# A change to a kernel

A Trainium2 kernel in raw Bass. Each change is traced through the code before it is run; then its result is given, and at the end why.

## The inputs

The reference program's inputs, by name, type and shape:

~~~text
x: float32 [3125, 128]
src: int32 [103125]
dst: int32 [103125]
L0_gnn_Wl1: float32 [128, 128]
L0_gnn_bl1: float32 [128]
L0_gnn_Wr1: float32 [128, 128]
L0_gnn_Wl2: float32 [128, 128]
L0_gnn_bl2: float32 [128]
L0_gnn_Wr2: float32 [128, 128]
L1_gnn_W_self: float32 [128, 128]
L1_gnn_b_self: float32 [128]
L1_gnn_W_neigh: float32 [128, 128]
L1_gnn_b_neigh: float32 [128]
L2_gnn_W_neigh1: float32 [128, 128]
L2_gnn_W_self1: float32 [128, 128]
L2_gnn_b_self1: float32 [128]
L2_gnn_W_neigh2: float32 [128, 128]
L2_gnn_W_self2: float32 [128, 128]
L2_gnn_b_self2: float32 [128]
L2_gnn_W_neigh3: float32 [128, 128]
L2_gnn_W_self3: float32 [128, 128]
L2_gnn_b_self3: float32 [128]
L3_gnn_Wq: float32 [128, 128]
L3_gnn_bq: float32 [128]
L3_gnn_Wk: float32 [128, 128]
L3_gnn_bk: float32 [128]
L3_gnn_Wv: float32 [128, 128]
L3_gnn_bv: float32 [128]
L3_gnn_Wo: float32 [128, 128]
L3_gnn_bo: float32 [128]
L3_gnn_gamma1: float32 [128]
L3_gnn_beta1: float32 [128]
L3_gnn_gamma2: float32 [128]
L3_gnn_beta2: float32 [128]
~~~

## The kernel

This version passes the check below. Parts that the changes do not touch are left out, as marked.

~~~python
from contextlib import ExitStack
import concourse.bass as bass
from concourse import mybir
F32 = mybir.dt.float32
BF16 = mybir.dt.bfloat16
I32 = mybir.dt.int32
ALU = mybir.AluOpType
ACT = mybir.ActivationFunctionType
AX = mybir.AxisListType
ENG = mybir.EngineType
P = 128
N = 3125
E = 103125
D = 128
H = 8
DH = D // H
NT = -(-N // P)
NP = NT * P
NA = 3136
# ... lines 20 to 22 left out
UB = 8
GB = 4
TB = -(-(-(-E // P)) // (2 * UB))
# ... lines 26 to 34 stand in the diff
NS = -(-E // (GC * P)) - SKIP
LASTBASE = N - P
LOWEST = 0.006737946999085467
QW = 42
QE = 8 * P
QN = GE // QE
# ... lines 41 to 52 left out
YW = PARTS * D
# ... lines 54 to 58 left out
LAG = {0: (0, 1, 0, 2), 1: (0, 1, 0, 3), 2: (1, 2, 3, 3), 3: (1, 2, 0, 2), 4: (0, 0, 0, 1), 5: (0, 0, 0, 1), 6: (0, 1, 0, 1)}
# ... lines 60 to 75 left out
    def value(self, scale=1):
        return self.c * scale if self.k is None else self.k * (self.m * scale) + self.c * scale
    def slot(self, n=2):
        return self.c % n
# ... lines 80 to 91 left out
class Chain:
    def __init__(self, engine, sem):
        self.engine, self.sem, self.steps, self.turned = engine, sem, 0, 0
    def start(self, ins):
        ins.then_inc(self.sem, 1)
        self.steps += 1
        return self.steps
    def wait(self, number):
        self.engine.wait_ge(self.sem, self.turned + number)
    def settle(self):
        self.engine.wait_ge(self.sem, self.turned + self.steps)
    def step(self, ins):
        self.start(ins)
        self.settle()
# ... lines 106 to 113 left out
def over_tiles(chain, step, lag, peeled=PEELED):
    for dt in range(peeled):
        before = chain.steps
# ... lines 117 to 123 left out
def over_tiles_ending(chain, step, lag, peeled=PEELED):
    for dt in range(peeled):
        before = chain.steps
# ... lines 127 to 146 left out
def program(nc, t):
    with ExitStack() as ctx:
# ... lines 149 to 162 left out
        v.ident = ctx.enter_context(nc.sbuf_tensor("ident", [P, P], F32))
# ... lines 164 to 171 left out
        counts = ctx.enter_context(nc.sbuf_tensor("counts", [P, NT * NA + D], BF16))
        v.query_stack = counts[:, STACK_AT * NA:NT * NA].rearrange("p (h n) -> p h n", n=NA)[:, :, 0:DN]
# ... lines 174 to 182 left out
class Room:
    def __init__(self, whole, start=0):
        self.whole, self.at = whole, start
    def take(self, name, shape, dt=F32):
        size = 1
        for n in shape[1:]:
            size *= n
        units = size * (1 if dt == BF16 else 2)
        piece = self.whole[0:shape[0], self.at:self.at + units]
        self.at += units + -units % 16
        assert self.at <= NT * NA + D, name
        piece = piece if dt == BF16 else piece.bitcast(dt)
        names = "abcd"[:len(shape) - 1]
        return piece.rearrange(f"p ({' '.join(names)}) -> p {' '.join(names)}", **dict(zip(names[1:], shape[2:])))
def phase(nc, stack, tag="", clear=False):
    handles = []
    def sb(name, shape, dt=F32):
        return stack.enter_context(nc.sbuf_tensor(name + tag, shape, dt))
    def ps(name, n):
        return [stack.enter_context(nc.psum_tensor(f"{name}{i}{tag}", [P, 512], F32)) for i in range(n)]
    def sem(name):
        if not clear:
            return stack.enter_context(nc.semaphore(name + tag))
# ... lines 206 to 213 left out
def build_counts(nc, t, v, counts):
    SB = 2 * GB
    KW = NT * WP
    MID = KW // 2
# ... lines 218 to 262 left out
        place = iota_b[:, MID:MID + P]
# ... lines 264 to 464 left out
            def step(g):
                two_squares(g + 1)
                one_hot(g)
                other_squares(g + 1)
# ... lines 469 to 500 left out
def dense_layers(nc, t, v, counts, by_edge=False):
    RING = 4
    with ExitStack() as ctx:
# ... lines 504 to 520 left out
        bias = [sb("bias_even", [P, 2 * D]), sb("bias_odd", [P, D])]
        inv = sb("inv_count", [P, NT])
        one = sb("one_f", [P, 1])
        root = sb("root", [P, 1])
# ... lines 525 to 536 left out
        stat = sb("stat", [P, RING, 24])
        z_bank, t_bank, d_bank = ps("z_bank", AHEAD), ps("t_bank", 2), ps("d_bank", 2)
        BN, MV, SS, FAC, CNT, SS2, NRM, CLIP, MAXN, RMAX, LOG1, LOG2, RSTD, NB, VE = (
            slice(0, 6), slice(6, 8), 8, 9, 10, 11, 12, 13, 14, 15, 16, 17, 18, 19, 20)
# ... lines 541 to 615 left out
            def store(p, dt):
                n = nth(ALL, p, dt)
                if p < 6:
                    (n + 1).count(sp, s_ready, held)
                    sp.dma_start(rows(v.s[p % 2], dt), s_out[:, n.slot(), 0:D]).then_inc(s_st[n.slot()], 16)
                else:
                    (dt + 1).count(sp, qkv_ready, held)
                    sp.dma_start(rows(v.kv, dt), qkv[:, dt.slot(), 0:2 * D]).then_inc(s_st[n.slot()], 16)
                    if by_edge:
                        sp.dma_start(rows(v.q_table, dt), qkv[:, dt.slot(), 2 * D:3 * D]).then_inc(q_st[dt.slot()], 16)
# ... lines 626 to 670 left out
                def step(dt):
                    first = dt.k is None and dt.c == 0
                    if not (p == 0 and dt.k is None and dt.c < 2):
                        load_next(p, dt)
                    if p and first:
                        sp.wait_ge(d_done, NT * p)
                        sp.wait_ge(s_ready, NT * p)
                        if p < 6:
                            load_weights(p + 1)
                    stage(lambda d: store_x(p, d), dt, LAG[p][0] + 1)
                    stage(lambda d: store_h(p, d), dt, LAG[p][1] + 1)
                    stage(lambda d: store(p, d), dt, min(LAG[p][3] + 2, PEELED - 1))
                    stage(lambda d: store_queries(p, d), dt, PEELED - 1)
                    stage(lambda d: store_keys(p, d), dt, PEELED - 1)
                    if p == 6 and not by_edge and dt.k is None and dt.c == DT + PEELED:
                        load_stack()
# ... lines 687 to 768 left out
                def step(dt):
                    new_x, norm, _, last = LAG[p]
                    if p < 6:
                        stage(lambda d: self_term(p, d), dt, last + 1)
                    stage(lambda d: h_norm(p, d), dt, norm)
                    stage(lambda d: deviation(p, d), dt, new_x)
                    stage(lambda d: sum_norm(p, d), dt, 0)
                    stage(lambda d: split_turned(p, d), dt, PEELED - 2)
# ... lines 777 to 780 left out
            def transpose(p, dt):
                n = nth(ALL, p, dt)
                (n + 1).count(pe, h_ready)
                (n - 1).count(pe, hT_ready)
                if p == 6 and not by_edge and dt.k is None and 2 <= dt.c < DT + 2:
                    (dt - 1).count(pe, qT_read)
                nc.tensor.transpose(t_bank[n.slot()][:, 0:P], h[:, n.slot(), :], v.ident[:, :]).then_inc(t_done, 1)
# ... lines 788 to 881 left out
                def step(dt):
                    if p and (dt.k is not None or dt.c < NT):
                        neighbour_sum(p, dt)
                        return
                    filling = dt.k is None and NT <= dt.c and 0 < p < 6 and not by_edge
                    if filling and dt.c == NT:
                        begin(p + 1, FILL[p][0])
                    stage(lambda d: transpose(p, d), dt, TURNED[p])
                    if filling:
                        begin(p + 1, FILL[p][1])
                    stage(lambda d: products(p, d), dt, TURNED[p])
                    if filling:
                        begin(p + 1, FILL[p][2])
                    if p == 0 and not by_edge:
                        stage(source_for_first_tiles, dt, PEELED - 1)
# ... lines 897 to 899 left out
        def scalar_passes(act, passes):
# ... lines 901 to 1000 left out
            for p in passes:
                def step(dt):
                    new_x, norm, log, last = LAG[p]
# ... lines 1004 to 1020 left out
        def vector_passes(dve, passes):
# ... lines 1022 to 1114 left out
            def input_step(dt):
                last = LAG[0][3] + 1
# ... lines 1117 to 1136 left out
            for p in passes:
# ... lines 1138 to 1140 left out
                def step(dt):
# ... lines 1142 to 1144 left out
                    x, norm, log, last = LAG[p]
# ... lines 1146 to 1172 left out
def attention(nc, t, v, counts):
    RG = GS
    LEAD_OF_GATHERS = 3
    QUERIES_AHEAD = 1
    QB = 1
    THIRD, THIRD_SHIFT = 171, 9
# ... lines 1179 to 1192 stand in the diff
    with ExitStack() as ctx:
        room = Room(counts)
        holes = [Room(counts, (STACK_AT + n) * NA + DN) for n in range(H)]
        sb, ps, sem = phase(nc, ctx)
        rows_kv = room.take("rows_kv", [P, RG, GC, 2 * D])
        rel_wide = room.take("rel_wide", [P, 2, GE], BF16)
# ... lines 1199 to 1206 left out
        h1, h2 = room.take("h1", [P, D]), room.take("h2", [P, 2, D])
        n2, n2T = room.take("n2", [P, D]), room.take("n2T", [P, D])
        out_sum, res = room.take("out_sum", [P, D]), room.take("res", [P, 2, D])
        key_stack = holes[0].take("key_stack", [P, 2, H, P], BF16)
        query_stack = v.query_stack
        values = room.take("values", [P, 2, H * HS])
        values_of_heads = values.rearrange("p b (h c) -> p (b h) c", h=H)
# ... lines 1214 to 1225 stand in the diff
        rel_cols = sb("a_rel", [P, NC])
        index = sb("a_index", [P, RG, GC], I32)
        score, clipped = sb("a_score", [P, 2, GC * H]), sb("a_clipped", [P, 2, GC * H])
        first_wide = sb("a_first", [P, LEAD + NG + 4], I32)
        based = sb("a_based", [P, LEAD + NG + 4])
        shift_col = sb("a_shift_col", [P, NG])
        den = sb("a_den", [P, 2, H])
        five, thousandth = sb("a_five", [P, 1]), sb("a_thousandth", [P, 1])
        stat, tile_stat = sb("a_stat", [P, 2, 12]), sb("a_tile_stat", [P, DT, 12])
        iota = sb("a_iota", [P, P])
        eps, inv_root = sb("a_eps", [P, 1]), sb("a_inv_root", [P, 1])
        query_lane, third = sb("a_query_lane", [P, 1]), sb("a_third", [P, 1], I32)
# ... lines 1238 to 1240 left out
        gamma1, beta1 = sb("a_gamma1", [P, D]), sb("a_beta1", [P, D])
        gamma2, beta2 = sb("a_gamma2", [P, 1]), sb("a_beta2", [P, 1])
        bo, ones_row = sb("a_bo", [1, D]), sb("a_ones", [1, P])
        q_bank, (acc_bank,), (small_bank,) = ps("aq_bank", QB), ps("acc_bank", 1), ps("at_bank", 1)
        (score_bank,), value_bank = ps("score_bank", 1), ps("value_bank", 2)
        (counts_bank,) = ps("counts_bank", 1)
# ... lines 1247 to 1259 left out
        h1_ready, var1, rstd1, var2, rstd2 = (sem(f"a_{n}") for n in ("h1", "var1", "rstd1", "var2", "rstd2"))
# ... lines 1261 to 1264 left out
        blank_ready, scored, limited, powered, weighed, valued, laid = (sem(f"a_{n}") for n in ("blank", "scored", "limited", "powered", "weighed", "valued", "laid"))
        sums_ready, sums_turned = sem("a_sums"), sem("a_sums_turned")
        tiles_ld, tiles_summed, tiles_var, tiles_rstd, tiles_n2 = (sem(f"a_tiles_{n}") for n in ("ld", "summed", "var", "rstd", "n2"))
        tiles_t, tiles_n2T, tiles_c, tiles_res, tiles_st = (sem(f"a_tiles_{n}") for n in ("t", "n2T", "c", "res", "st"))
# ... lines 1269 to 1273 left out
        def group(g):
            return g.k is not None or 0 <= g.c < NG
        def tile(g):
# ... lines 1277 to 1299 stand in the diff
            return value_bank[i // 4][:, i % 4 * P:i % 4 * P + P]
        def over_steps(step, chain=None, per_turn=0):
            for i in range(PAIR):
                step(*steps_from(i))
            def turn(k):
                for i in range(PAIR):
                    step(*steps_from(PAIR + i, k))
            turns = TURNS
            if chain is None:
# ... lines 1309 to 1315 stand in the diff
            sp.dma_start(first_wide[:, :], t["group_first"][0:LEAD + NG + 4].partition_broadcast(P)).then_inc(first_ld, 16)
            def bases(pair, k=None):
                at = pair * 2 if k is None else k * 2 + pair * 2
                _, regs = nc.values_load_multi_w_load_instructions(
                    v.bases[0:1, bass.ds(at, 5)], engines=(ENG.SP,), min_val=0, max_val=LASTBASE,
                    skip_runtime_bounds_check_because="bounded above by the min, below by the node numbers")
                first = pair * 2 * QN + QN if k is None else k * (2 * QN) + (pair * 2 * QN + QN)
                _, query_regs = nc.values_load_multi_w_load_instructions(
# ... lines 1324 to 1326 left out
            def load_wide(g):
                if g.c >= 2:
                    sp.wait_ge(spread_ready, (g - 1).value(GS))
# ... lines 1330 to 1339 left out
            def load_tile(g):
# ... lines 1341 to 1344 left out
                for first in range(0, P, GATHER_PART):
                    last = min(first + GATHER_PART, P)
# ... lines 1347 to 1351 left out
            def load_h(o, base):
                (o - 1).count(sp, h1_ready, held)
                sp.dma_start(h_in[:, o.slot(), :], v.h[bass.ds(base, P), :]).then_inc(h_ld[o.slot()], 16)
            def load_x(o, base):
                (o - 1).count(sp, res_ready, held)
                sp.dma_start(x_in[:, o.slot(), :], v.x[2][bass.ds(base, P), :]).then_inc(x_ld[o.slot()], 16)
            def store(o, base):
                (o + 1).count(sp, res_ready, held)
                sp.wait_ge(out_st, (o + 1).value(16))
                sp.sem_inc(held, 1)
                sp.dma_start(t["out"][bass.ds(base, P), :], res[:, o.slot(), :]).then_inc(out_st, 16)
# ... lines 1363 to 1377 left out
            _, first_bases = nc.values_load_multi_w_load_instructions(
# ... lines 1379 to 1381 left out
            sp.dma_start(rel_cols[:, SKIP * GC:NC], v.rel_cols[:, SKIP * GC:NC]).then_inc(cols_ld, 16)
            load_tile(Num(0))
            sp.dma_start(src_cols[:, SKIP * GC:NC], t["src_cols"][:, SKIP * GC:NC]).then_inc(src_ld, 16)
# ... lines 1385 to 1388 left out
            sp.dma_start(gamma1[:, :], t["L3_gnn_gamma1"].partition_broadcast(P)).then_inc(w_ld, 16)
            sp.dma_start(beta1[:, :], t["L3_gnn_beta1"].partition_broadcast(P)).then_inc(w_ld, 16)
            sp.dma_start(gamma2[:, :], t["L3_gnn_gamma2"].rearrange("(p a) -> p a", a=1)).then_inc(w_ld, 16)
            sp.dma_start(beta2[:, :], t["L3_gnn_beta2"].rearrange("(p a) -> p a", a=1)).then_inc(w_ld, 16)
            turn(Num(1), regs, 1)
            with sp.Fori(0, TURNS) as k:
                regs = bases(1, k)
                for i in range(2):
                    turn(Num(2 + i, k, 2), regs, i)
# ... lines 1398 to 1419 stand in the diff
        def _(pool):
            def step(s, g, j):
                if sub(s):
                    (s - (RG - 2)).count(pool, index_ready, held)
                    (s - (RG - 1)).count(pool, msg_done, held)
                    (s - (LEAD_OF_GATHERS - 1)).count(pool, prod_done, held)
                    preloaded = s.k is None and s.c < RG - 1
                    for c in range(GC):
                        column = v.first_index[:, s.c * GC + c:s.c * GC + c + 1] if preloaded else index[:, j, c:c + 1]
                        nc.gpsimd.indirect_dma_start(rows_kv[:, j, c, :], None, v.kv,
                                                     bass.IndirectOffsetOnAxis(column, 0)).then_inc(gathered[j], 16)
                    if s.k is None and s.c == 0:
                        nc.gpsimd.iota(iota[:, :].bitcast(I32), [[1, P]], base=0, channel_multiplier=0).then_inc(iota_ready, 1)
                        pool.wait_ge(iota_ready, 1)
                        nc.gpsimd.tensor_copy(iota[:, :], iota[:, :].bitcast(I32)).then_inc(iota_ready, 1)
# ... lines 1435 to 1439 left out
        def _(act):
            chain = Chain(act, act_steps)
            nc.scalar.preload_act_table_set("natural_log_exp_and_others")
            def stage_index(s, j):
                nc.scalar.activation(index[:, j, :], src_cols[:, bass.ds((s + SKIP).value(GC), GC)], ACT.Copy).then_inc(index_ready, 1)
# ... lines 1445 to 1450 left out
            def one_hot(s, g, j, squared):
                (s - (PAIR - 1)).count(act, q_done)
                chain.wait(squared)
                nc.scalar.activation(node_of_edge[:, g.slot(), j * GC * P:(j + 1) * GC * P], apart[:, s.slot(), :],
                                     ACT.Relu, bias=one[:, :], scale=-1.0).then_inc(spread_ready, 1)
            act.wait_ge(lane_ready, 1)
            for i in range(GS):
                one_hot(Num(i), Num(0), i, square(Num(i), Num(0), i))
            act.wait_ge(src_ld, 16)
# ... lines 1460 to 1471 stand in the diff
                chain.step(nc.scalar.activation(stat[:, i, LOG:LOG + 1], stat[:, i, MV.start + 1:MV.stop], ACT.Ln, bias=eps[:, :]))
                nc.scalar.activation(stat[:, i, RSTD:RSTD + 1], stat[:, i, LOG:LOG + 1], ACT.Exp, scale=-0.5).then_inc(ready, 1)
# ... lines 1474 to 1477 left out
            def step(s, g, j):
# ... lines 1479 to 1482 left out
                if sub(s):
                    (s + 1).count(act, clip_done)
                    (s - 1).count(act, msg_done)
                    nc.scalar.activation(weights[:, s.slot(), :, :], clipped[:, s.slot(), :].rearrange("p (c h) -> p c h", c=GC),
                                         ACT.Exp).then_inc(weigh_done, 1)
# ... lines 1488 to 1492 left out
                now = heads(s, g, j)
# ... lines 1494 to 1504 left out
                if s.k is None and s.c == SUMS_AT:
                    act.wait_ge(valued, NT * UNITS)
                    for b in range(2):
                        nc.scalar.activation(head_sums[b], value_bank[b][:, :], ACT.Copy).then_inc(sums_ready, 1)
                if s.k is None and s.c == SUMS_AT + 1:
                    act.wait_ge(sums_turned, 1)
                    for i in range(DT):
# ... lines 1512 to 1519 stand in the diff
                    (o + 1).count(act, t_done)
                    o.count(act, c_done)
                    nc.scalar.activation(n2T[:, :], t_bank, ACT.Identity, bias=beta2[:, :], scale=gamma2[:, :]).then_inc(n2T_ready, 1)
# ... lines 1523 to 1536 left out
                def rstd_of_batch(b, nth_root):
                    act.wait_ge(tiles_var, nth_root)
                    now = tile_stat[:, of_batch(b), :]
                    chain.step(nc.scalar.activation(now[:, :, LOG:LOG + 1], now[:, :, MV.start + 1:MV.stop], ACT.Ln, bias=eps[:, :]))
                    nc.scalar.activation(now[:, :, RSTD:RSTD + 1], now[:, :, LOG:LOG + 1], ACT.Exp, scale=-0.5).then_inc(tiles_rstd, 1)
                for b in batches(s, 0):
                    rstd_of_batch(b, 1 + b)
                for b in batches(s, 1):
                    rstd_of_batch(b, 3 + b)
# ... lines 1546 to 1553 stand in the diff
        @block.tensor
        def _(pe):
            pe.wait_ge(consts, 6)
# ... lines 1557 to 1568 left out
            def value(g, h):
                u = unit(g, h)
                if h == 0:
                    if g.k is None and g.c == 0:
                        pe.wait_ge(blank_ready, 3)
                        blank = values_of_heads[:, 0:H // 2, HC:HS]
                        for b in range(2):
                            nc.tensor.matmul(value_bank[b][:, :].rearrange("p (h n) -> p h n", n=P), blank[:, 0, :], blank, start=True, stop=False)
# ... lines 1577 to 1597 stand in the diff
                    return
                if side:
                    unit(g, H).count(pe, weighed)
                    ins = nc.tensor.matmul(counts_bank[:, 0:SIDE], ident_b, tile_counts[:, g.slot(), WIDE:DN], start=True, stop=True)
                else:
                    if g.k is None and g.c == 0:
                        pe.wait_ge(blank_ready, 3)
                    tile_landed(pe, g)
                    unit(g, 0).count(pe, weighed)
                    ins = nc.tensor.matmul(counts_bank[:, 0:WIDE], ident_b, tile_counts[:, g.slot(), 0:WIDE], start=True, stop=True)
                ins.then_inc(laid, 1)
            def score(g, h):
                u = unit(g, h)
                if h == 0:
                    tile_landed(pe, g)
                u.count(pe, limited)
# ... lines 1614 to 1627 stand in the diff
                    score(g, h)
                for gv, h in heads(s2, g, j - 2):
                    value(gv, h)
                if sub(s2):
# ... lines 1632 to 1636 left out
                    (s2 + 1).count(pe, exp_done)
                    for c in range(GC):
# ... lines 1639 to 1649 stand in the diff
                last = g1.k is None and g1.c == NG - 1
                if j == (0 if last else 1) and group(g1):
# ... lines 1652 to 1655 left out
                def turn_over(o):
# ... lines 1657 to 1659 left out
                    nc.tensor.transpose(t_bank, n2[:, :], v.ident[:, :]).then_inc(t_done, 1)
# ... lines 1661 to 1671 left out
                    project(g2)
                for o in late(s, 4):
# ... lines 1674 to 1689 stand in the diff
            turn, turns = over_steps(step)
            with pe.Fori(0, turns) as k:
# ... lines 1692 to 1694 left out
        def _(dve):
# ... lines 1696 to 1700 left out
            nc.vector.memset(five[:, :], 5.0).then_inc(consts, 1)
# ... lines 1702 to 1719 left out
            def attended(o, tot):
# ... lines 1721 to 1726 left out
                nc.vector.tensor_tensor(h1[:, :], h1[:, :], h_in[:, o.slot(), :], ALU.add).then_inc(h1_ready, 1)
# ... lines 1728 to 1730 left out
                nc.vector.bn_aggr(stat[:, 0, MV], stat[:, 0, BN]).then_inc(var1, 1)
            def normed(y, x, i):
                return nc.vector.scalar_tensor_tensor(y, x, stat[:, i, MV.start:MV.start + 1],
                                                      stat[:, i, RSTD:RSTD + 1].to_broadcast([P, D]), ALU.subtract, ALU.mult)
            def refine(i):
                var, root = stat[:, i, MV.start + 1:MV.stop], stat[:, i, RSTD:RSTD + 1]
                step_ = stat[:, i, LOG:LOG + 1]
                chain.step(nc.vector.scalar_tensor_tensor(step_, var, EPS_LN, root, ALU.add, ALU.mult))
                chain.step(nc.vector.scalar_tensor_tensor(step_, step_, -0.5, root, ALU.mult, ALU.mult))
                chain.step(nc.vector.scalar_tensor_tensor(root, step_, 1.5, root, ALU.add, ALU.mult))
            def first_norm(o):
# ... lines 1742 to 1750 stand in the diff
            def second_norm(o):
                (o + 1).count(dve, rstd2)
                refine(1)
                o.count(dve, t_done)
                normed(n2[:, :], h2[:, o.slot(), :], 1).then_inc(n2_ready, 1)
            def result(o):
                (o + 1).count(dve, c_done)
                chain.step(nc.vector.scalar_tensor_tensor(out_sum[:, :], c_bank, 0.0, h2[:, o.slot(), :], ALU.max, ALU.add))
                o.landed(dve, x_ld)
# ... lines 1760 to 1771 stand in the diff
            def refine_batch(b):
                now = tile_stat[:, of_batch(b), :]
                var, root, step_ = now[:, :, MV.start + 1:MV.stop], now[:, :, RSTD:RSTD + 1], now[:, :, LOG:LOG + 1]
                chain.step(nc.vector.scalar_tensor_tensor(step_, var, EPS_LN, root, ALU.add, ALU.mult))
# ... lines 1776 to 1791 stand in the diff
                chain.settle()
                chain.step(nc.vector.tensor_tensor(h1_now, h1_now, h_all[b], ALU.add))
                moments_of_batch(h1_now, b)
# ... lines 1795 to 1818 stand in the diff
            chain.step(nc.vector.memset(upper, 5.0))
            dve.wait_ge(cols_ld, 16)
            dve.wait_ge(consts, 5)
            def step(s, g, j):
                s1 = s - 1
                if sub(s):
                    turn = (s.c // RG + 1) * 16 * GC
                    dve.wait_ge(gathered[j], turn if s.k is None else s.k * (PAIR // RG * 16 * GC) + turn)
                    (s + 1).count(dve, q_done)
                    nc.vector.tensor_tensor(prod[:, :].rearrange("p (c d) -> p c d", c=GC), q_bank[s.slot(QB)][:, :].rearrange("p (c d) -> p c d", c=GC),
                                            rows_kv[:, j, :, 0:D], ALU.mult).then_inc(prod_done, 1)
                    (s - (MR - 1)).count(dve, agg_done)
                    s.count(dve, weigh_done)
                    nc.vector.tensor_tensor(pick[:, s.slot(MR), :, :], rel_cols[:, bass.ds((s + SKIP).value(GC), GC)].unsqueeze(2).to_broadcast([P, GC, P]),
                                            places.unsqueeze(1).to_broadcast([P, GC, P]), ALU.is_equal).then_inc(pick_done, 1)
# ... lines 1834 to 1836 left out
                if sub(s1):
                    (s1 + 1).count(dve, weigh_done)
                    wide = msg[:, s1.slot(MR), :, :]
                    nc.vector.tensor_tensor(wide[:, :, 0:D].rearrange("p c (h d) -> p c h d", h=H),
                                            rows_kv[:, (j - 1) % RG, :, D:2 * D].rearrange("p c (h d) -> p c h d", h=H),
                                            weights[:, s1.slot(), :, :].unsqueeze(3).to_broadcast([P, GC, H, DH]), ALU.mult).then_inc(msg_done, 1)
                if sub(s):
                    (s + 1).count(dve, sum_done)
                    nc.vector.scalar_tensor_tensor(clipped[:, s.slot(), :], score[:, s.slot(), :], -5.0,
                                                   upper.to_broadcast([P, GC * H]), ALU.max, ALU.min).then_inc(clip_done, 1)
                for gw, h in heads(s1, g, j - 1):
                    u = unit(gw, h)
# ... lines 1849 to 1857 stand in the diff
                if j == 2 and early(g2):
                    result(g2)
# ... lines 1860 to 1878 left out
                    first_norm_batch(b)
                for b in batches(s, 2):
# ... lines 1881 to 1887 stand in the diff
    _, _, sem = phase(nc, stack, f"_ge{tag}", clear=True)
    width = 2 * D if attend else YW
# ... lines 1890 to 1899 left out
    same, before = sb("same", [P, P], dt), sb("before", [P, P])
# ... lines 1901 to 1916 left out
    with nc.Block() as block:
        @block.sync
        def _(sp):
# ... lines 1920 to 1934 left out
        def _(pool):
# ... lines 1936 to 1957 left out
        def _(act):
# ... lines 1959 to 1969 left out
        def _(pe):
# ... lines 1971 to 1979 left out
        def _(dve):
# ... lines 1981 to 1986 left out
            def chunk(k):
                at = bass.ds(k, 1)
# ... lines 1989 to 2016 left out
def sum_by_edge(nc, t, v, work, bank, table, tag):
    room = Room(work, 4 * (YW + H))
    with ExitStack() as stack:
        add_by_edge(nc, t, v, room.take, stack, tag, bank, table)
def attention_by_edge(nc, t, v, work):
    with ExitStack() as ctx:
        room = Room(work)
        sums = room.take("sums", [P, 2, NP])
        with ExitStack() as edge:
            bank = edge.enter_context(nc.psum_tensor("ga_bank", [P, 512], F32))
            add_by_edge(nc, t, v, room.take, edge, "_a", bank)
        with ExitStack() as edge:
            sb, ps, sem = phase(nc, edge, clear=True)
            rows_, wide = sb("gs_rows", [P, TW]), sb("gs_wide", [P, D])
            bank, = ps("gs_bank", 1)
            ld, widened, done, copied, held = (sem(f"gs_{n}") for n in ("ld", "widened", "done", "copied", "held"))
            with nc.Block() as block:
                @block.sync
                def _(sp):
# ... lines 2036 to 2041 left out
                def _(dve):
# ... lines 2043 to 2047 left out
                def _(pe):
# ... lines 2049 to 2053 left out
                def _(act):
# ... lines 2055 to 2059 left out
def finish(nc, t, v, sums, tag=""):
    with ExitStack() as ctx:
        sb, ps, sem = phase(nc, ctx, tag)
        RING = 4
# ... lines 2064 to 2072 left out
        h1 = sb("f_h1", [P, RING, D])
# ... lines 2074 to 2079 left out
        stat = sb("f_stat", [P, 2, RING, 12])
        BN, MV, VE, RSTD = slice(0, 6), slice(6, 8), 8, 9
# ... lines 2082 to 2096 left out
            def load_h(dt):
                (dt - (RING - 1)).count(sp, a_read, held)
                sp.dma_start(h_in[:, dt.slot(RING), :], rows(v.h, dt)).then_inc(h_ld[dt.slot(RING)], 16)
            def load_x(dt):
                (dt - (RING - 1)).count(sp, res_ready, held)
                sp.dma_start(x_in[:, dt.slot(RING), :], rows(v.x[2], dt)).then_inc(x_ld[dt.slot(RING)], 16)
            def store(dt, n=P):
                (dt + 1).count(sp, res_ready, held)
                sp.dma_start(t["out"][bass.ds(dt.value(P), n), :], res[0:n, dt.slot(RING), :]).then_inc(st[dt.slot(RING)], 16)
            def step(dt):
                stage(load_h, dt, 0)
                stage(load_x, dt, 1)
                stage(store, dt, LAST)
# ... lines 2110 to 2130 left out
                chain.step(nc.gpsimd.tensor_tensor(n2_now, n2_now, vectors["gamma2"][:, :], ALU.mult))
                nc.gpsimd.tensor_tensor(n2_now, n2_now, vectors["beta2"][:, :], ALU.add).then_inc(n2_ready, 1)
# ... lines 2133 to 2138 left out
            def step(dt):
                stage(deviation(0), dt, FIRST)
                stage(scale, dt, SECOND + 1)
                stage(result, dt, LAST)
                stage(deviation(1), dt, SECOND)
# ... lines 2144 to 2162 left out
            def step(dt):
                stage(transpose_values, dt, 0)
                stage(transpose_normed, dt, SECOND + 1)
                stage(product, dt, SECOND + 1)
# ... lines 2167 to 2177 left out
            def step(dt):
                stage(relu, dt, LAST)
                stage(copy, dt, SECOND + 1)
# ... lines 2181 to 2190 left out
                def normed(x, tile, i, y):
                    s = stat[:, i, tile.slot(RING), :]
                    (tile + 1).count(dve, rstd_ready[i])
                    return nc.vector.tensor_scalar(y, x, s[:, MV.start:MV.start + 1], s[:, RSTD:RSTD + 1], ALU.subtract, ALU.mult)
# ... lines 2195 to 2206 left out
                    gamma_step = chain.start(nc.vector.tensor_tensor(h2_now, h2_now, vectors["gamma1"][:, :], ALU.mult))
# ... lines 2208 to 2220 left out
                    beta_step = chain.start(nc.vector.tensor_tensor(h2_now, h2_now, vectors["beta1"][:, :], ALU.add))
# ... lines 2222 to 2273 left out
        elif name in TRANSPOSED:
            a = a.T
        elif name in ("L3_gnn_Wk", "L3_gnn_Wq"):
            arrays[f"w{name[-1]}_turned"] = np.ascontiguousarray(a.reshape(D, H, DH).transpose(0, 2, 1).reshape(D, D))
        elif name in ("L3_gnn_bk", "L3_gnn_bq"):
# ... lines 2279 to 2286 left out
~~~

## The check

Each version is built for the chip and then run in the instruction-level simulator with its race detector on. The run must end, and the outputs must be finite and agree with the reference within bounds. A version can fail by a data race, a semaphore race, a deadlock, NaN or inf, wrong values, a read of memory that it has not written, or a refusal by the build. The simulator fills memory that was never written with NaN and refuses most reads of bytes that still belong to an earlier tile. The race detector takes semaphore waits and drains, with what follows from them, as order. Queue order serves between TensorE's matmuls and transposes, except in the row-tile case below; on another engine it does not order a compute instruction's write after an earlier compute instruction's read, whatever the distance. It also counts as data races, when nothing orders them, two engines on one PSUM bank and 32-partition quadrant, reads included; two matmuls from different row tiles of one tiling mode into one bank and quadrant; and two Pool instructions in which different Q7 cores both read or both write the same 16 partitions, the cores being counted from each operand's start partition. A wait on an engine's compute instruction covers its earlier compute instructions. Most reads of SBUF or PSUM bytes last written under another tensor's name are refused, padding included.

## Change 1, to the kernel above

~~~diff
--- before.py
+++ after.py
@@ -26,9 +26,9 @@
 GC = 4
 GS = 6
 GE = GC * GS * P
-DT = 6
+DT = 7
 DN = DT * P
-SKIP = 48
+SKIP = 56
 E0 = SKIP * GC * P
 STACK_AT = NT - H
 NG = -(-(E - E0) // GE)
@@ -1179,14 +1179,15 @@
     MR = 6
     PAIR = 2 * GS
     TURNS = (NT - 1) // 2 - 1
-    UNITS = 2 * GS
+    UNITS = 2 * H
+    OF_STEP = ((0, 1, 2), (3, 4, 5), (6, 7), (8, 9), (10, 11, 12), (13, 14, 15))
     HC = DH + 1
     HS, ALONE = P + HC, H - 1
     WIDE_TILES, SIDE = GC, DN - GC * P
     LAST_AT = GS * NG + 1
-    BATCH = DT // 2
+    BATCHES = ((0, 4), (4, DT))
     GATHER_PART, SUMS_AT = PARTS * DH, GS * (NT + 1) - 4
-    PR = 6
+    PR = 8
     WIDE = GC * P
     BN, MV, LOG, RSTD = slice(0, 6), slice(6, 8), 8, 9
     TILES_AT = SUMS_AT + 2
@@ -1214,12 +1215,13 @@
         ident_b = room.take("ident_b", [P, P], BF16)
         tile_counts = room.take("tile_counts", [P, 2, DN], BF16)
         weighted = [holes[1 + n // 2].take("weighted", [P, WIDE]) for n in range(PR)]
-        room_below = holes[4].take("room_below", [P, 2, WIDE])
+        room_below = holes[6].take("room_below", [P, 2, WIDE])
         head_sums = [holes[5].take("head_sums", [P, WIDE]) for n in range(2)]
         tile_total = room.take("tile_total", [P, DT, TW])
-        n2T_all = room.take("n2T_all", [P, BATCH, D])
-        h_all, x_all, h1_all, h2_all = (
-            [query_stack[:, 2 * n + b, :].bitcast(F32).rearrange("p (t d) -> p t d", d=D) for b in range(2)] for n in range(4))
+        n2T_all = room.take("n2T_all", [P, 4, D])
+        late_holes = [Room(counts, (STACK_AT + n) * NA + DN) for n in (0, 6, 1, 2)]
+        h_all, x_all, h1_all, h2_all = ([all_tiles[:, a:b, :] for a, b in BATCHES]
+                                        for all_tiles in [hole.take("tiles", [P, DT, D]) for hole in late_holes])
         assert room.at <= STACK_AT * NA
         key_rows = v.kt.rearrange("(r h) n -> r (h n)", h=H)
         src_cols = sb("a_src", [P, NC], I32)
@@ -1277,23 +1279,25 @@
             return g.k is not None or 0 <= g.c < NT
         def unit(g, h):
             return Num(g.c * UNITS + h, g.k, 2 * UNITS)
+        def nodes(h):
+            return WIDE if h < H else SIDE
         def tile_landed(engine, g):
             turn = (g.c // 2 + 1) * 80
             engine.wait_ge(tile_ld[g.slot()], turn if g.k is None else g.k * 80 + turn)
-        def pair_of_heads(u):
-            return (2 * (u - H), 2 * (u - H) + 1)
         def heads(s, g, j):
             if j < 0:
                 g, j = g - 1, j + GS
-            return [(g, 2 * j), (g, 2 * j + 1)] if tile(g) else []
+            return [(g, u) for u in OF_STEP[j]] if tile(g) else []
         def late(s, lag):
             return [Num(NG - 1)] if s.k is None and s.c - LAST_AT == lag else []
         def batches(s, lag):
             return [b for b in range(2) if s.k is None and s.c - TILES_AT - b == lag]
         def of_batch(b):
-            return slice(b * BATCH, b * BATCH + BATCH)
-        def batch_bank(bank):
-            return bank[:, 0:BATCH * D].rearrange("p (t d) -> p t d", d=D)
+            return slice(*BATCHES[b])
+        def size(b):
+            return BATCHES[b][1] - BATCHES[b][0]
+        def batch_bank(bank, b):
+            return bank[:, 0:size(b) * D].rearrange("p (t d) -> p t d", d=D)
         def early(g):
             return g.k is not None or 0 <= g.c < NG - 1
         def tile_bank(i):
@@ -1309,7 +1313,7 @@
                 return turn, turns
             chain.loop(turns, per_turn, turn)
         def tail(step):
-            for i in range(PAIR * (TURNS + 1), LAST_AT + 6):
+            for i in range(PAIR * (TURNS + 1), max(LAST_AT + 6, TILES_AT + 5)):
                 step(*steps_from(i))
         @block.sync
         def _(sp):
@@ -1398,22 +1402,20 @@
             p = TURNS + 1
             row, query_regs = bases(p)
             turn(Num(2 * p), (row, query_regs), 0)
-            load_h(Num(NG - 1), row[3])
             sp.wait_ge(scored, NT * UNITS)
+            sp.wait_ge(powered, NT * UNITS)
             for b in range(2):
-                first = b * BATCH * P
-                sp.dma_start(h_all[b], v.h[first:first + BATCH * P, :].rearrange("(t p) d -> p t d", p=P)).then_inc(tiles_ld, 16)
-                sp.dma_start(x_all[b], v.x[2][first:first + BATCH * P, :].rearrange("(t p) d -> p t d", p=P)).then_inc(tiles_ld, 16)
-            store(Num(NG - 3), row[1])
-            load_x(Num(NG - 1), row[3])
+                nodes = slice(BATCHES[b][0] * P, BATCHES[b][1] * P)
+                sp.dma_start(h_all[b], v.h[nodes, :].rearrange("(t p) d -> p t d", p=P)).then_inc(tiles_ld, 16)
+                sp.dma_start(x_all[b], v.x[2][nodes, :].rearrange("(t p) d -> p t d", p=P)).then_inc(tiles_ld, 16)
+            store(Num(NG - 2), row[1])
             def store_batch(b):
                 sp.wait_ge(tiles_res, b + 1)
-                sp.dma_start(t["out"][b * BATCH * P:b * BATCH * P + BATCH * P, :].rearrange("(t p) d -> p t d", p=P),
+                sp.dma_start(t["out"][BATCHES[b][0] * P:BATCHES[b][1] * P, :].rearrange("(t p) d -> p t d", p=P),
                              x_all[b]).then_inc(tiles_st, 16)
+            store(Num(NG - 1), row[2])
             store_batch(0)
-            store(Num(NG - 2), row[2])
             store_batch(1)
-            store(Num(NG - 1), row[3])
             sp.wait_ge(tiles_st, 32)
             sp.wait_ge(out_st, NG * 16 + 16)
         @block.gpsimd
@@ -1460,12 +1462,13 @@
             def below(s, g, h):
                 u = unit(g, h)
                 (u + 1).count(act, scored)
-                nc.scalar.activation(room_below[:, u.slot(), :], score_bank[:, :], ACT.Relu, bias=five[:, :], scale=-1.0).then_inc(limited, 1)
+                nc.scalar.activation(room_below[:, u.slot(), 0:nodes(h)], score_bank[:, 0:nodes(h)], ACT.Relu, bias=five[:, :],
+                                     scale=-1.0).then_inc(limited, 1)
             def power(s, g, h):
                 u = unit(g, h)
                 (u - (PR - 1)).count(act, valued)
                 (u + 1).count(act, limited)
-                nc.scalar.activation(weighted[u.slot(PR)], room_below[:, u.slot(), :], ACT.Exp, bias=five[:, :],
+                nc.scalar.activation(weighted[u.slot(PR)][:, 0:nodes(h)], room_below[:, u.slot(), 0:nodes(h)], ACT.Exp, bias=five[:, :],
                                      scale=-1.0).then_inc(powered, 1)
             def rstd(o, i, var, ready):
                 (o + 1).count(act, var)
@@ -1512,8 +1515,7 @@
                         sums = tile_bank(i)[:, 0:ALONE * HC].rearrange("p (h c) -> p h c", c=HC)
                         nc.scalar.activation(tile_total[:, i, 0:ALONE * DH].rearrange("p (h d) -> p h d", d=DH), sums[:, :, 0:DH], ACT.Copy)
                         nc.scalar.activation(tile_total[:, i, D:D + ALONE], sums[:, :, DH:HC].rearrange("p h a -> p (h a)"), ACT.Copy)
-                        first = i // 2 * HC
-                        alone = tile_bank(DT + i % 2)[:, first:first + HC]
+                        alone = tile_bank(DT)[:, i * HC:i * HC + HC]
                         nc.scalar.activation(tile_total[:, i, ALONE * DH:D], alone[:, 0:DH], ACT.Copy)
                         nc.scalar.activation(tile_total[:, i, D + ALONE:TW], alone[:, DH:HC], ACT.Copy).then_inc(tiles_summed, 1)
                 def turned(o):
@@ -1546,8 +1548,11 @@
                 for b in batches(s, 2):
                     act.wait_ge(tiles_t, b + 1)
                     act.wait_ge(tiles_c, b)
-                    nc.scalar.activation(n2T_all[:, :, :], batch_bank(score_bank), ACT.Identity, bias=beta2[:, :], scale=gamma2[:, :]).then_inc(tiles_n2T, 1)
+                    nc.scalar.activation(n2T_all[:, 0:size(b), :], batch_bank(score_bank, b), ACT.Identity, bias=beta2[:, :], scale=gamma2[:, :]).then_inc(tiles_n2T, 1)
                 for _, h in now[1:2]:
+                    power(s, g, h)
+                for _, h in now[2:3]:
+                    below(s, g, h)
                     power(s, g, h)
             over_steps(step, chain, 4 + PAIR)
             tail(step)
@@ -1577,21 +1582,17 @@
                     tile_landed(pe, g)
                 (u + 1).count(pe, weighed)
                 last = g.k is None and g.c == NT - 1
-                def placed(i, third=None):
-                    start = i * P if third is None else ALONE * HS - third * HC
+                def placed(i, place=None):
+                    start = i * P if place is None else ALONE * HS - place * HC
                     return values[:, g.slot(), start:start + P]
-                def half(n):
-                    return weighted[u.slot(PR)][:, n * SIDE:n * SIDE + SIDE]
                 if h < ALONE:
                     ins = nc.tensor.matmul(value_bank[0][:, :], placed(h), weighted[u.slot(PR)], start=False, stop=last and h == ALONE - 1)
-                elif h == ALONE:
-                    for n in range(2):
-                        ins = nc.tensor.matmul(value_bank[1][:, SIDE:2 * SIDE], placed(h, n), half(n), start=False, stop=False)
+                elif h % H == ALONE:
+                    for n in range(nodes(h) // P):
+                        ins = nc.tensor.matmul(value_bank[1][:, SIDE:WIDE], placed(ALONE, h // H * WIDE_TILES + n),
+                                               weighted[u.slot(PR)][:, n * P:n * P + P], start=False, stop=last and n == DT - WIDE_TILES - 1 and h > H)
                 else:
-                    for n, i in enumerate(pair_of_heads(h)):
-                        at = SIDE if i == ALONE else 0
-                        ins = nc.tensor.matmul(value_bank[1][:, at:at + SIDE], placed(i, 2 if i == ALONE else None), half(n),
-                                               start=False, stop=last and i == ALONE)
+                    ins = nc.tensor.matmul(value_bank[1][:, 0:SIDE], placed(h - H), weighted[u.slot(PR)][:, 0:SIDE], start=False, stop=False)
                 ins.then_inc(valued, 1)
             def lay_counts(g, side):
                 if not tile(g):
@@ -1614,14 +1615,13 @@
                 if h < H:
                     ins = nc.tensor.matmul(score_bank[:, :], key_stack[:, g.slot(), h, :], query_stack[:, h, 0:WIDE], start=True, stop=True)
                 else:
-                    for n, i in enumerate(pair_of_heads(h)):
-                        ins = nc.tensor.matmul(score_bank[:, n * SIDE:n * SIDE + SIDE], key_stack[:, g.slot(), i, :], query_stack[:, i, WIDE:DN],
-                                               start=True, stop=True)
+                    ins = nc.tensor.matmul(score_bank[:, 0:SIDE], key_stack[:, g.slot(), h - H, :], query_stack[:, h - H, WIDE:DN],
+                                           start=True, stop=True)
                 ins.then_inc(scored, 1)
             def step(s, g, j):
                 spread(s + QUERIES_AHEAD, g + (j + QUERIES_AHEAD) // GS, (j + QUERIES_AHEAD) % GS)
-                if j in (1, GS - 1):
-                    lay_counts(g, j == GS - 1)
+                if j in (1, 4):
+                    lay_counts(g, j == 4)
                 s2 = s - 2
                 now = heads(s, g, j)
                 for _, h in now[0:1]:
@@ -1639,11 +1639,11 @@
                         ins = nc.tensor.matmul(acc_bank[:, 0:TW], pick[:, s2.slot(MR), c, :], msg[:, s2.slot(MR), c, :],
                                                start=j == 2 and c == 0, stop=False)
                     ins.then_inc(agg_done, 1)
-                for _, h in now[1:2]:
+                for _, h in now[1:3]:
                     score(g, h)
                 if s.k is None and s.c == SUMS_AT:
                     pe.wait_ge(sums_ready, 2)
-                    for i in range(DT + 2):
+                    for i in range(DT + 1):
                         ins = nc.tensor.transpose(tile_bank(i), head_sums[i // 4][:, i % 4 * P:i % 4 * P + P], v.ident[:, :])
                     ins.then_inc(sums_turned, 1)
                 g1, g2 = g - 1, g - 2
@@ -1674,16 +1674,16 @@
                     project(o)
                 for b in batches(s, 3):
                     pe.wait_ge(tiles_n2T, b + 1)
-                    for i in range(BATCH):
-                        c_now = batch_bank(value_bank[b])[:, i, :]
+                    for i in range(size(b)):
+                        c_now = batch_bank(value_bank[b], b)[:, i, :]
                         nc.tensor.matmul(c_now, n2T_all[:, i, :], wo[:, :], start=True, stop=False)
                         ins = nc.tensor.matmul(c_now, ones_row[:, :], bo[:, :], start=False, stop=True)
                     ins.then_inc(tiles_c, 1)
                 for b in batches(s, 2):
                     pe.wait_ge(tiles_n2, b + 1)
                     pe.wait_ge(tiles_n2T, b)
-                    for i in range(BATCH):
-                        ins = nc.tensor.transpose(batch_bank(score_bank)[:, i, :], h1_all[b][:, i, :], v.ident[:, :])
+                    for i in range(size(b)):
+                        ins = nc.tensor.transpose(batch_bank(score_bank, b)[:, i, :], h1_all[b][:, i, :], v.ident[:, :])
                     ins.then_inc(tiles_t, 1)
             for i in range(QUERIES_AHEAD):
                 spread(Num(i), Num(0), i)
@@ -1742,9 +1742,8 @@
                 h2_now = h2[:, o.slot(), :]
                 (o + 1).count(dve, rstd1)
                 refine(0)
-                chain.step(normed(h2_now, h1[:, :], 0))
-                chain.step(nc.vector.tensor_tensor(h2_now, h2_now, gamma1[:, :], ALU.mult))
-                chain.step(nc.vector.tensor_tensor(h2_now, h2_now, beta1[:, :], ALU.add))
+                chain.step(nc.vector.scalar_tensor_tensor(h2_now, h1[:, :], stat[:, 0, MV.start:MV.start + 1], gamma1[:, :], ALU.subtract, ALU.mult))
+                chain.step(nc.vector.scalar_tensor_tensor(h2_now, h2_now, stat[:, 0, RSTD:RSTD + 1], beta1[:, :], ALU.mult, ALU.add))
                 chain.step(nc.vector.bn_stats(stat[:, 1, BN], h2_now))
                 dve.sem_inc(held, 1)
                 nc.vector.bn_aggr(stat[:, 1, MV], stat[:, 1, BN]).then_inc(var2, 1)
@@ -1760,12 +1759,13 @@
                 dve.wait_ge(out_st, (o + 1).value(16))
                 nc.vector.tensor_tensor(res[:, o.slot(), :], out_sum[:, :], x_in[:, o.slot(), :], ALU.add).then_inc(res_ready, 1)
             def moments_of_batch(x, b):
-                for i in range(BATCH):
-                    chain.start(nc.vector.bn_stats(tile_stat[:, b * BATCH + i, BN], x[:, i, :]))
+                now = tile_stat[:, of_batch(b), :]
+                for i in range(size(b)):
+                    chain.start(nc.vector.bn_stats(now[:, i, BN], x[:, i, :]))
                 chain.settle()
-                for i in range(BATCH):
-                    ins = nc.vector.bn_aggr(tile_stat[:, b * BATCH + i, MV], tile_stat[:, b * BATCH + i, BN])
-                    if i < BATCH - 1:
+                for i in range(size(b)):
+                    ins = nc.vector.bn_aggr(now[:, i, MV], now[:, i, BN])
+                    if i < size(b) - 1:
                         chain.start(ins)
                 chain.settle()
                 ins.then_inc(tiles_var, 1)
@@ -1776,16 +1776,17 @@
                 chain.step(nc.vector.scalar_tensor_tensor(step_, step_, -0.5, root, ALU.mult, ALU.mult))
                 chain.step(nc.vector.scalar_tensor_tensor(root, step_, 1.5, root, ALU.add, ALU.mult))
             def normed_of_batch(y, x, b, i):
-                mean, root = tile_stat[:, b * BATCH + i, MV.start:MV.start + 1], tile_stat[:, b * BATCH + i, RSTD:RSTD + 1]
+                now = tile_stat[:, of_batch(b), :]
+                mean, root = now[:, i, MV.start:MV.start + 1], now[:, i, RSTD:RSTD + 1]
                 return nc.vector.scalar_tensor_tensor(y[:, i, :], x[:, i, :], mean, root.to_broadcast([P, D]), ALU.subtract, ALU.mult)
             def attended_batch(b):
-                dve.wait_ge(tiles_summed, b * BATCH + BATCH)
+                dve.wait_ge(tiles_summed, BATCHES[b][1])
                 now, h1_now = tile_total[:, of_batch(b), :], h1_all[b]
                 chain.step(nc.vector.tensor_scalar(now[:, :, D:TW], now[:, :, D:TW], 0.001, None, ALU.add))
                 chain.step(nc.vector.reciprocal(now[:, :, D:TW], now[:, :, D:TW]))
                 if b == 0:
                     dve.wait_ge(tiles_ld, 64)
-                for i in range(BATCH):
+                for i in range(size(b)):
                     chain.start(nc.vector.tensor_tensor(h1_now[:, i, :].rearrange("p (h d) -> p h d", h=H),
                                                         now[:, i, 0:D].rearrange("p (h d) -> p h d", h=H),
                                                         now[:, i, D:TW].unsqueeze(2).to_broadcast([P, H, DH]), ALU.mult))
@@ -1795,24 +1796,28 @@
             def first_norm_batch(b):
                 dve.wait_ge(tiles_rstd, 1 + b)
                 refine_batch(b)
-                for i in range(BATCH):
-                    chain.start(normed_of_batch(h2_all[b], h1_all[b], b, i))
+                now = tile_stat[:, of_batch(b), :]
+                for i in range(size(b)):
+                    chain.start(nc.vector.scalar_tensor_tensor(h2_all[b][:, i, :], h1_all[b][:, i, :], now[:, i, MV.start:MV.start + 1],
+                                                               gamma1[:, :], ALU.subtract, ALU.mult))
                 chain.settle()
-                chain.step(nc.vector.tensor_tensor(h2_all[b], h2_all[b], gamma1[:, :].unsqueeze(1).to_broadcast([P, BATCH, D]), ALU.mult))
-                chain.step(nc.vector.tensor_tensor(h2_all[b], h2_all[b], beta1[:, :].unsqueeze(1).to_broadcast([P, BATCH, D]), ALU.add))
+                for i in range(size(b)):
+                    chain.start(nc.vector.scalar_tensor_tensor(h2_all[b][:, i, :], h2_all[b][:, i, :], now[:, i, RSTD:RSTD + 1],
+                                                               beta1[:, :], ALU.mult, ALU.add))
+                chain.settle()
                 moments_of_batch(h2_all[b], b)
             def second_norm_batch(b):
                 dve.wait_ge(tiles_rstd, 3 + b)
                 refine_batch(b)
-                for i in range(BATCH):
+                for i in range(size(b)):
                     ins = normed_of_batch(h1_all[b], h2_all[b], b, i)
-                    if i < BATCH - 1:
+                    if i < size(b) - 1:
                         chain.start(ins)
                 chain.settle()
                 ins.then_inc(tiles_n2, 1)
             def result_batch(b):
                 dve.wait_ge(tiles_c, b + 1)
-                chain.step(nc.vector.scalar_tensor_tensor(h_all[b], batch_bank(value_bank[b]), 0.0, h2_all[b], ALU.max, ALU.add))
+                chain.step(nc.vector.scalar_tensor_tensor(h_all[b], batch_bank(value_bank[b], b), 0.0, h2_all[b], ALU.max, ALU.add))
                 nc.vector.tensor_tensor(x_all[b], h_all[b], x_all[b], ALU.add).then_inc(tiles_res, 1)
             dve.wait_ge(iota_ready, 2)
             chain.step(nc.vector.tensor_copy(places, iota[:, :]))
@@ -1849,9 +1854,8 @@
                     (u + 1).count(dve, powered)
                     if h in (0, H):
                         Num(gw.c * 2 + 1 + h // H, gw.k, 4).count(dve, laid)
-                    now = weighted[u.slot(PR)].rearrange("p (a n) -> p a n", a=1 if h < H else 2)
-                    edges = counts_bank[:, 0:WIDE].unsqueeze(1) if h < H else counts_bank[:, 0:SIDE].unsqueeze(1).to_broadcast([P, 2, SIDE])
-                    nc.vector.scalar_tensor_tensor(now, now, LOWEST, edges, ALU.max, ALU.mult).then_inc(weighed, 1)
+                    now = weighted[u.slot(PR)][:, 0:nodes(h)]
+                    nc.vector.scalar_tensor_tensor(now, now, LOWEST, counts_bank[:, 0:nodes(h)], ALU.max, ALU.mult).then_inc(weighed, 1)
                 g1, g2 = g - 1, g - 2
                 if j == 0 and group(g):
                     shift_nodes(g)
@@ -1881,7 +1885,7 @@
                     second_norm_batch(b)
                 for b in batches(s, 3):
                     result_batch(b)
-            over_steps(step, chain, 2 * 15)
+            over_steps(step, chain, 2 * 14)
             tail(step)
 def add_by_edge(nc, t, v, sb, stack, tag, bank, table=None):
     attend = table is None
~~~

### Trace

1. The hunks in order:
   - Constants: DT 6→7 (DN 768→896), SKIP 48→56.
   - Attention constants: UNITS 12→16, `OF_STEP`, `BATCHES` ((0,4),(4,7)), PR 6→8.
   - Buffers: `room_below` to hole 6, `weighted` to holes 1–4, `n2T_all` to 4 tiles, four batch tensors to holes 0, 6, 1, 2.
   - Helpers: `nodes`, `heads`, `of_batch`, `size`, `batch_bank`.
   - `tail`: new end.
   - SP ending: one group fewer, an added `powered` wait, stores reordered.
   - ACT: `below`/`power` widths, the `alone` read, `n2T_all` width, a third head.
   - PE: `value`, `score`, `lay_counts` at j 1 and 4, DT+1 transposes, batch loops.
   - DVE: fused `first_norm`, batch loops, weighing width, chain count 2*14.

2. Counts. E0 = 56*512 = 28672, so NG = ceil(74453/3072) = 25 (was 26) and NS = 202-56 = 146. LAST_AT = 151, SUMS_AT = 152, TILES_AT = 154. TURNS = 11, so the tail starts at step 144 and ends before max(157, 159) = 159. The last batch action, `batches(s, 3)` for b=1, falls at 154+1+3 = 158, inside. The last late steps lie below 157. The new `max` is needed and sufficient.

3. Holes. Each hole has 3136-896 = 2240 bf16 units. `key_stack` takes 2*8*128 = 2048; two fp32 `weighted` take 2048; `room_below` 2048; two `head_sums` 2048; a [P,7,128] fp32 tensor 1792. All fit. The main room grows by 272 + 256 + 256 = 784 units (1568 bytes) for `tile_total`, `n2T_all` and `tile_counts`; its total cannot be formed because some takes are left out.

4. Do the batch tensors overwrite live bytes? `h_all` covers `key_stack`, last read by scores; SP waits `scored, NT * UNITS` = 400, and 3+3+2+2+3+3 = 16 units per tile for 25 tiles gives 400. `x_all` covers `room_below`, last read by `power`; the added `powered` wait of 400 closes it. `h1_all` and `h2_all` cover `weighted` slots 0–3. DVE writes them after `tiles_summed`, which ACT raises after `sums_turned`, itself after `sums_ready` and `valued` 400. That orders the last PE reads. All bytes are slices of `counts`, so the tensor name does not change.

5. Unit ring. `unit` steps 32 per turn, a multiple of 8 and of 2, so slots are constant in the loop. `power` waits `u - 7` on `valued`, so unit u-8 has been consumed. At PE step s the values of step s-2 precede the scores of heads 1 and 2; at most 3+3 units then lie unvalued, and 7 with head 0 before them. Eight slots suffice, so no cycle arises there.

6. Third head. PE scores `now[1:3]`; each score waits `limited` for the previous unit, and ACT reaches `below` of head 1 on its own order, then `power` of head 1, then `below` of head 2. `below` of head 2 rewrites head 0's slot of `room_below`. Is that ordered after `power` of head 0 on the same engine? `power` of head 1 first waits `limited` of head 1, which covers ACT instructions issued before that `below`. This covers `power` of head 0 if it was issued before `below` of head 1. Those calls are in left-out lines (1494–1504). Nothing printed contradicts it. The next step's head 0 rewrites head 1's slot, and `power` of head 2 waited on a `below` issued after `power` of head 1, so that is covered.

7. Values. Head data sits at h*145, 17 columns, with zeros after. `placed(h)` starts at h*128, so rows 17h to 17h+16; for h=6 that is 102–118. For ALONE, start = 1015 - 17*place. With place 6 it is 913, above the end of head 6's data, 887; with place 0 the window ends at 1143, below 1160. Output rows are 17*place, at most 118. Head 7 does places 0–3 with four 128-column pieces; unit 15 does places 4–6 with three. Both go to columns 384:512, while units 8–14 use 0:384. The blank matmul opens the whole bank, and later ones use start=False, which the Trainium skill's PSUM page makes accumulation. The closing stop falls at n = 2 of unit 15, the last.

8. Readout. Transposes cover tile_bank 0–7; `alone` reads `tile_bank(DT)` = bank 1 columns 384:512 at i*17, matching place i. Tiles 4–6 are bank 1 columns 0:384. `tiles_summed` of 4 precedes batch 0's chain to value_bank[0], and 7 precedes value_bank[1]. Bank sharing is ordered. Four tiles of 128 fp32 fill exactly one 2 KiB bank.

9. `counts_bank`. Side counts are laid at j=4 after `unit(g, H)` weighed, i.e. units 0–7. Those come from j=0,1,2 and are weighed at DVE steps 1–3. DVE needs the side for unit 8 at step 4, and PE lays it at the start of its step 4. The next wide waits 16(g+1), whose last unit is weighed at the next group's j=0; PE lays at j=1. No cycle. Side units write and read only 384 columns, so nothing unwritten is read.

10. DVE chain. The norm, gamma and beta in `first_norm` go from three chain steps to two; twice per turn, 2*15 becomes 2*14. The formula (h1-mean)*gamma, then *rstd+beta, is unchanged in value. The [P,1] scalars are fp32 pointers into `stat`, legal on VectorE. In the batch form, each pass is settled before the next reads it. `scalar_tensor_tensor` in the weighing has one PSUM tensor input, `counts_bank`; in `result_batch` likewise one.

11. `score_bank` and `n2T_all` between batches: PE waits `tiles_n2T, b` before transposes and ACT waits `tiles_c, b` before rewriting `n2T_all`. At step 157 PE runs lag 3 of b=0 before lag 2 of b=1, in the needed order.

12. SP ending. Old stores used row[1], row[2], row[3] for groups 23, 24, 25; now 23 and 24 use row[1] and row[2], the same bases. Only group 25 had explicit h and x loads, so `turn` at 24 must load group 24. Tile loads are issued before any wait for results 23 or 24, so `attended_batch`, waiting `tiles_ld` 64, cannot be held up. `result` of 24 waits for store 23, issued earlier. `store(Num(NG - 1))` precedes `store_batch(0)`; result 24 comes by step 156 and batch 0's at 157, so it does not block. The final `NG * 16 + 16` agrees with 25 stores. `nodes = slice(...)` shadows the helper only inside the SP function, where printed code does not call it.

13. Lookahead. Loops end at step 143, group 23, with NS = 146 now only two beyond the loop. A lookahead of one group reaches 24, which exists. Staging of indices ahead reads `src_cols` at (s+56)*4; the call and NC are left out, as are the guards in `turn` at 24 and the parity of peeled tiles for p == 6 with DT = 7. The printed lines show no overrun.

14. Weighing. Every printed change of count, slot and bank closes. The riskiest new access is the `x_all` DMA over `room_below` in hole 6, closed by `sp.wait_ge(powered, NT * UNITS)`. What remains is the left-out lookahead and the dense phase's use of DT. The forecast is a pass.

Verdict before the run: it passes the check (chance of passing: 70 in 100).

### Result

The version passed the check. It also gave the right result on a Trainium2 chip.

## Why change 1 passed

A near version failed with a data race:

~~~text
RaceCondition: Single-core race (core 0)
READ(counts) without proper synchronization with prior op WRITE(counts) which is Activation instruction #1626, but this READ is only synchronized with Activation instructions through #1625.
Prior Instruction I-16239 : ACT Activation wait:S[a_limited]>=R[Activation_tmp_16233] out=[dt.float32@counts_set+30752:[[39264, 128], [1, 384]]] in=[dt.float32@counts_set+33888:[[39264, 128], [1, 384]], dt.float32@a_five_set:[[1, 128], [1, 1]], -1, 0] func=ActivationFunctionType.Exp  update:S[a_powered]++1
[cut]
~~~

From that version to this one:

~~~diff
--- before.py
+++ after.py
@@ -1188,5 +1188,5 @@
     BATCHES = ((0, 4), (4, DT))
     GATHER_PART, SUMS_AT = PARTS * DH, GS * (NT + 1) - 4
-    PR = 6
+    PR = 8
     WIDE = GC * P
     BN, MV, LOG, RSTD = slice(0, 6), slice(6, 8), 8, 9
@@ -1216,9 +1216,9 @@
         tile_counts = room.take("tile_counts", [P, 2, DN], BF16)
         weighted = [holes[1 + n // 2].take("weighted", [P, WIDE]) for n in range(PR)]
-        room_below = holes[4].take("room_below", [P, 2, WIDE])
+        room_below = holes[6].take("room_below", [P, 2, WIDE])
         head_sums = [holes[5].take("head_sums", [P, WIDE]) for n in range(2)]
         tile_total = room.take("tile_total", [P, DT, TW])
         n2T_all = room.take("n2T_all", [P, 4, D])
-        late_holes = [Room(counts, (STACK_AT + n) * NA + DN) for n in (0, 4, 1, 2)]
+        late_holes = [Room(counts, (STACK_AT + n) * NA + DN) for n in (0, 6, 1, 2)]
         h_all, x_all, h1_all, h2_all = ([all_tiles[:, a:b, :] for a, b in BATCHES]
                                         for all_tiles in [hole.take("tiles", [P, DT, D]) for hole in late_holes])
~~~

The place most easily broken is the `weighted` ring across the loop's turn. `slot` returns `self.c % n` and ignores the turn, while `unit` counts `2 * UNITS` = 32 units per turn. A lagging reader names the previous turn's unit with a smaller constant: `heads` takes `g - 1`, so the unit ACT wrote as constant 63 is read as 31. Both give slot 7 under `PR = 8`, since 32 is a multiple of 8.

The near version had `PR = 6`, and 32 % 6 = 2. Unit 63 was written to slot 3, yet read as 31 from slot 1. The message fits: `counts_set+30752` is the second half of hole 2, slot 3 there, and 384 columns mark a side unit, as unit 63 is. The reader is not named. Likely it is the PE matmul in `value` that names global unit 59 as 27, also slot 3: its waits cover `below` of unit 63 (likely #1625), but not the `power` of unit 63 (#1626) that wrote there.

The ring rule comes from the code. Earlier `UNITS = 2 * GS` gave 24 units per turn, which 6 divides. Eight buffers also need hole 4, so `room_below` and `x_all` move to hole 6.

The trace in hindsight. The forecast was right. Step 5 decided it: "a multiple of 8 and of 2, so slots are constant in the loop"; it did not spell out that lagging readers use constants 32 lower.

Step 6 is false in "The next step's head 0 rewrites head 1's slot": that holds only after a step of three units. After (6, 7), unit 8 shares the slot of unit 6, which is head 0.

Step 6 rested on left-out lines for the order of `below` and `power`; the simulator pass settles that no race was met there. Steps 2, 12 and 13 rested on left-out lines for the late stages, the turn's loads and the lookahead; the pass settles those for the simulator. The right result on the chip is a separate run.

To carry over. When a change alters the units per loop turn and slots come from the constant part of an index alone, check that the units per turn are a multiple of every ring length, using the lagging readers' names at the turn boundary.
